# A change to a kernel

A Trainium2 kernel in raw Bass. Each change is traced through the code before it is run; then its result is given, and at the end why.

## The inputs

From the reference program:

~~~python
kernel_name = 'mk_adj_preln_d2_adj_r2_b007f1'
~~~

The reference program's inputs, by name, type and shape:

~~~text
x: float32 [64, 128, 128]
adj: float32 [128, 128]
L0_gnn_Wg0: float32 [128, 128]
L0_gnn_bg0: float32 [128]
L0_gnn_Wg1: float32 [128, 128]
L0_gnn_bg1: float32 [128]
L0_gnn_Wih: float32 [4, 512, 128]
L0_gnn_Whh: float32 [4, 512, 128]
L0_gnn_bih: float32 [4, 512]
L0_gnn_bhh: float32 [4, 512]
L1_gnn_W: float32 [3, 128, 128]
L1_gnn_bias: float32 [128]
~~~

## The kernel

This version passes the check below.

~~~python
from collections import namedtuple
from contextlib import ExitStack
import concourse.bass as bass
from concourse import mybir
F32 = mybir.dt.float32
F32R = mybir.dt.float32r
ALU = mybir.AluOpType
ACT = mybir.ActivationFunctionType
B, T, D = 64, 128, 128
G = 16
GROUPS = B // G
HB = G // 2
STREAMS = 2
PACK = 512 // T
QUARTERS = 4
HBANKS = HB // PACK
EPS = 1e-5
ADJ_PARTS = 3
I, F, C, O = range(4)
FIRST_STEP = (I, C, O)
LATER_STEP = (I, C, F, O)
F_READ = LATER_STEP.index(F) + 1
SKIPS = (1, 2, 3, 4)
def lstm_units():
    units = []
    for p in SKIPS:
        chunks = max(1, (T // p) * HB // 512)
        nw = (T // p) // chunks
        for c in range(chunks):
            for j in range(p):
                for s in range(STREAMS):
                    units.append((p, s, j, c * nw, nw, FIRST_STEP if j == 0 else LATER_STEP))
    return units
UNITS = lstm_units()
GATES_BEFORE = [sum(len(u[5]) for u in UNITS[:k]) for k in range(len(UNITS) + 1)]
GATES = GATES_BEFORE[-1]
STEPS_OF = [2 if u[5] == FIRST_STEP else 4 for u in UNITS]
STEPS_BEFORE = [sum(STEPS_OF[:k]) for k in range(len(UNITS) + 1)]
STEPS = STEPS_BEFORE[-1]
def last_unit(k, s):
    return next((n for n in range(k - 1, -1, -1) if UNITS[n][1] == s), None)
LAST_OF = [last_unit(len(UNITS), s) for s in range(STREAMS)]
ADJP, OUTP = "adj", "out"
Plan = namedtuple("Plan", [
    "at",
    "after_f",
    "chunks",
    "read_after",
    "read_ahead",
    "out_before",
])
def both(n):
    return (ADJP, n), (OUTP, n - 1)
START = {(1, 1): ((ADJP, 0),), (2, 0): both(1), (2, 1): both(2), (2, 2): both(3),
         (3, 0): both(4), (3, 1): both(5), (3, 2): both(6)}
STEADY = Plan(
    at={**START, (4, 0): both(7), (4, 1): both(8), (4, 2): both(9), (5, 0): both(10), (5, 1): ((OUTP, 10),),
        (7, 4): ((ADJP, 11),), (9, 0): both(12), (10, 1): ((OUTP, 12),),
        (13, 4): ((ADJP, 13),), (15, 0): both(14), (15, 2): both(15), (16, 1): ((OUTP, 15),)},
    after_f=(11, 13), chunks=((0, 3), (3, 3), (6, 3), (9, 2), (11, 2), (13, 3)),
    read_after={2: 0, 3: 1, 4: 2, 5: 3}, read_ahead={10: 4, 16: 5}, out_before={7: 4, 11: 5, 17: 6})
LATE = Plan(
    at={**START, (4, 0): ((OUTP, 6),), (7, 4): ((ADJP, 7),), (9, 0): both(8), (10, 1): ((OUTP, 8),),
        (13, 4): ((ADJP, 9),), (15, 0): both(10), (15, 2): both(11), (16, 1): ((OUTP, 11),)},
    after_f=(7, 9), chunks=((0, 3), (3, 3), (6, 1), (7, 2), (9, 3), (12, 4)),
    read_after={2: 0, 3: 1, 4: 2}, read_ahead={10: 3, 16: 4}, out_before={7: 3, 11: 4, 17: 5})
CHUNKS = len(STEADY.chunks)
TAIL = range(LATE.chunks[-1][0], G)
NORM_AT, SPLIT_AT = 0, 2
CELL_EARLY = (1, 2, 15)
def chunk_of(plan, n):
    c = next(c for c, (first, size) in enumerate(plan.chunks) if first <= n < first + size)
    return c, n == plan.chunks[c][0], n == sum(plan.chunks[c]) - 1
LN_STATS_AT = {4 + k: range(3 * k, min(3 * k + 3, G)) for k in range(6)}
LN_COMBINE_AT = 10
LN_APPLY_AT = {12 + k: (2 * k, 2 * k + 1) for k in range(G // 2)}
LN_RELU_AT = {15: 0, 19: 1}
def program(nc, x_tbd, adj_t, wg0, bg0_col, wg1, bg1, wih_t, whh_t, bih_t, bhh_t, w_l1, bias, out_tbd):
    with ExitStack() as ctx:
        def sb(name, shape, dt=F32):
            return ctx.enter_context(nc.sbuf_tensor(name, shape, dt))
        def sem(name):
            return ctx.enter_context(nc.semaphore(name))
        X = sb("X", [T, B, D])
        H0 = sb("H0", [T, G, D])
        H3 = sb("H3", [T, G, D])
        H3H = sb("H3H", [T, HB, D], F32R)
        H3L = sb("H3L", [T, HB, D], F32R)
        U = sb("U", [128, STREAMS, HB * T])
        Z = sb("Z", [128, STREAMS, HB * T])
        Y = sb("Y", [T, STREAMS, HB * D])
        UK = sb("UK", [128, 4, ADJ_PARTS * T])
        HH = sb("HH", [128, STREAMS, T, HB], F32R)
        HL = sb("HL", [128, STREAMS, T, HB], F32R)
        SH = sb("SH", [128, STREAMS, 512], F32R)
        SL = sb("SL", [128, STREAMS, 512], F32R)
        GT = sb("GT", [128, STREAMS, 4, 512])
        CS = sb("CS", [128, STREAMS, 512])
        IC = sb("IC", [128, STREAMS, 512])
        TC = sb("TC", [128, STREAMS, 512])
        HT = sb("HT", [128, STREAMS, 512])
        WI = sb("WI", [D, 4, 4 * D])
        WH = sb("WH", [D, 3, 4 * D])
        WIH = sb("WIH", [D, 4, 4 * D], F32R)
        WIL = sb("WIL", [D, 4, 4 * D], F32R)
        WHH = sb("WHH", [D, 3, 4 * D], F32R)
        WHL = sb("WHL", [D, 3, 4 * D], F32R)
        ADJ = sb("ADJ", [T, T])
        ADJ3 = sb("ADJ3", [T, ADJ_PARTS, T])
        ADJ3H = sb("ADJ3H", [T, ADJ_PARTS, T], F32R)
        ADJ3L = sb("ADJ3L", [T, ADJ_PARTS, T], F32R)
        WG0 = sb("WG0", [D, D])
        WG1 = sb("WG1", [D, D])
        WL1 = sb("WL1", [D, ADJ_PARTS, D])
        BG0 = sb("BG0", [D, 1])
        BG0T = sb("BG0T", [D, T])
        BG1 = sb("BG1", [T, D])
        BIAS = sb("BIAS", [T, D])
        BI = sb("BI", [D, 16])
        BH = sb("BH", [D, 16])
        BG = sb("BG", [D, 16])
        ONES = sb("ONES", [T, D])
        IDENT = sb("IDENT", [128, 128])
        IDENTR = sb("IDENTR", [128, 128], F32R)
        ST1 = sb("ST1", [T, G, 6])
        MINUS1 = sb("MINUS1", [T, G])
        SHIFT1 = sb("SHIFT1", [T, G])
        VE1 = sb("VE1", [T, G])
        RS1 = sb("RS1", [T, G])
        ST2 = sb("ST2", [T, G, 6])
        MINUS2 = sb("MINUS2", [T, G])
        SHIFT2 = sb("SHIFT2", [T, HB])
        LN = sb("LN", [T, 5, G])
        VE2 = sb("VE2", [T, G])
        RS2 = sb("RS2", [T, G])
        NHALF = sb("NHALF", [T, G])
        PS = ctx.enter_context(nc.psum_tensor("PS", [128, 8, 512], F32))
        x_quarter = [sem(f"x_quarter{q}") for q in range(QUARTERS)]
        x_rest = sem("x_rest")
        w_adj = sem("w_adj")
        w_gcn = sem("w_gcn")
        w_lstm = sem("w_lstm")
        w_late = sem("w_late")
        consts = sem("consts")
        split_w = sem("split_w")
        bias_ready = sem("bias_ready")
        rowsum_mm = sem("rowsum_mm")
        bn1 = sem("bn1")
        ln_step = sem("ln_step")
        var1 = sem("var1")
        rs1 = sem("rs1")
        shift1 = sem("shift1")
        norm1 = sem("norm1")
        h0_first = sem("h0_first")
        h0_ready = sem("h0_ready")
        u_mm = sem("u_mm")
        u_sb = sem("u_sb")
        z_mm = sem("z_mm")
        z_sb = sem("z_sb")
        h1_ready = sem("h1_ready")
        y_mm = sem("y_mm")
        y_sb = sem("y_sb")
        out_ready = sem("out_ready")
        v_mm = sem("v_mm")
        h_high = sem("h_high")
        h_low = sem("h_low")
        gate_mm = sem("gate_mm")
        gate_act = sem("gate_act")
        lstm_step = sem("lstm_step")
        cell_ready = sem("cell_ready")
        tanh_ready = sem("tanh_ready")
        h_out = sem("h_out")
        t_mm = sem("t_mm")
        x2_ready = sem("x2_ready")
        bn2 = sem("bn2")
        var2 = sem("var2")
        rs2 = sem("rs2")
        shift2 = sem("shift2")
        norm2 = sem("norm2")
        h3_first = sem("h3_first")
        h3_high = sem("h3_high")
        h3_second = sem("h3_second")
        xb_ready = sem("xb_ready")
        uk_mm = sem("uk_mm")
        uk_sb = sem("uk_sb")
        out_mm = sem("out_mm")
        stored = sem("stored")
        COMBINE = 5
        def bank(s, n):
            return PS[:, 4 * s + n, :]
        def as_batches(ap):
            return ap.rearrange("p (b t) -> p b t", b=PACK)
        def windows(h, s, p, j, w0, nw):
            first = p * w0 + j
            return h[:, s, first:first + p * (nw - 1) + 1:p, :]
        def wait_apart(eng, sem, count, met, met_count):
            count = count if isinstance(count, int) else eng.snap(count)
            eng.wait_ge(met, met_count)
            eng.wait_ge(sem, count)
        block = ctx.enter_context(nc.Block())
        @block.sync
        def _(sp):
            for q in range(QUARTERS):
                part = slice(q * G // QUARTERS, (q + 1) * G // QUARTERS)
                sp.dma_start(X[:, part, :], x_tbd[:, part, :]).then_inc(x_quarter[q], 16)
                if q == 0:
                    sp.dma_start(ADJ[:, :], adj_t).then_inc(w_adj, 16)
            sp.dma_start(WG0[:, :], wg0).then_inc(w_gcn, 16)
            sp.dma_start(BG0[:, :], bg0_col).then_inc(w_gcn, 16)
            sp.dma_start(WG1[:, :], wg1).then_inc(w_gcn, 16)
            sp.dma_start(BG1[:, :], bg1.rearrange("(a n) -> a n", a=1).broadcast_to([T, D])).then_inc(w_gcn, 16)
            sp.dma_start(BI[:, :], bih_t).then_inc(w_gcn, 16)
            sp.dma_start(BH[:, :], bhh_t).then_inc(w_gcn, 16)
            sp.dma_start(WI[:, :, :], wih_t).then_inc(w_lstm, 16)
            sp.dma_start(WH[:, :, :], whh_t).then_inc(w_lstm, 16)
            sp.dma_start(WL1[:, :, :], w_l1).then_inc(w_late, 16)
            sp.dma_start(BIAS[:, :], bias.rearrange("(a n) -> a n", a=1).broadcast_to([T, D])).then_inc(w_late, 16)
            for g in range(1, GROUPS):
                sp.dma_start(X[:, g * G:(g + 1) * G, :], x_tbd[:, g * G:(g + 1) * G, :]).then_inc(x_rest, 16)
            def store(i, plan):
                for c, (first, size) in enumerate(plan.chunks):
                    sp.wait_ge(out_ready, CHUNKS * i + c + 1)
                    part = bass.ds(i * G + first, size)
                    sp.dma_start(out_tbd[:, part, :], X[:, part, :]).then_inc(stored, 16)
            with sp.Fori(0, GROUPS - 2) as i:
                store(i, STEADY)
            store(GROUPS - 2, LATE)
            store(GROUPS - 1, STEADY)
            sp.wait_ge(stored, 16 * GROUPS * CHUNKS)
        @block.gpsimd
        def _(pool):
            pool.memset(ONES[:, :], 1.0).then_inc(consts, 1)
            pool.memset(NHALF[:, :], -0.5).then_inc(consts, 1)
            def rstd(ve, var, count, rs, done, lo, hi):
                pool.wait_ge(var, count)
                pool.tensor_tensor(rs[:, lo:hi], ve[:, lo:hi], NHALF[:, lo:hi], ALU.pow).then_inc(done, 1)
            pool.wait_ge(consts, 2)
            for q in range(QUARTERS):
                part = slice(q * G // QUARTERS, (q + 1) * G // QUARTERS)
                rstd(VE1, var1, 2 * q + 2, RS1, rs1, part.start, part.stop)
                pool.wait_ge(rs1, q + 1)
                pool.tensor_tensor(SHIFT1[:, part], MINUS1[:, part], RS1[:, part], ALU.mult).then_inc(shift1, 1)
            pool.wait_ge(w_lstm, 32)
            done = 0
            for p in range(4):
                pairs = [(WI[:, p, :], WIH[:, p, :], WIL[:, p, :])]
                if p:
                    pairs.append((WH[:, p - 1, :], WHH[:, p - 1, :], WHL[:, p - 1, :]))
                for w, high, low in pairs:
                    pool.tensor_copy(high, w).then_inc(split_w, 1)
                    done += 1
                    pool.wait_ge(split_w, done)
                    pool.tensor_tensor(low, w, high.bitcast(F32), ALU.subtract).then_inc(split_w, 1)
                    done += 1
            pool.memset(IDENT[:, :], 0.0).then_inc(consts, 1)
            pool.wait_ge(consts, 3)
            pool.affine_select(out=IDENT[:, :], in_=IDENT[:, :], compare_op=ALU.not_equal, fill=1.0,
                               base=0, pattern=[[-1, 128]], channel_multiplier=1).then_inc(consts, 1)
            pool.wait_ge(consts, 4)
            pool.tensor_copy(IDENTR[:, :], IDENT[:, :]).then_inc(consts, 1)
            pool.wait_ge(w_adj, 16)
            for k, (op, sign) in enumerate(((ALU.is_equal, 1), (ALU.is_gt, 1), (ALU.is_gt, -1))):
                pool.affine_select(out=ADJ3[:, k, :], in_=ADJ[:, :], compare_op=op, fill=0.0,
                                   base=0, pattern=[[-sign, T]], channel_multiplier=sign).then_inc(consts, 1)
            pool.wait_ge(consts, 8)
            pool.tensor_copy(ADJ3H[:, :, :], ADJ3[:, :, :]).then_inc(consts, 1)
            pool.wait_ge(consts, 9)
            pool.tensor_tensor(ADJ3L[:, :, :], ADJ3[:, :, :], ADJ3H[:, :, :].bitcast(F32),
                               ALU.subtract).then_inc(consts, 1)
            pool.wait_ge(w_late, 32)
            def group(i, more):
                if more:
                    rstd(VE1, var1, 2 * (QUARTERS + i + 1), RS1, rs1, 0, G)
                for s in range(STREAMS):
                    rstd(VE2, var2, 2 * STREAMS * i + 2 * s + 2, RS2, rs2, HB * s, HB * s + HB)
                    if s == 0:
                        pool.wait_ge(rs2, STREAMS * i + 1)
                        pool.tensor_tensor(SHIFT2[:, :], MINUS2[:, 0:HB], RS2[:, 0:HB], ALU.mult).then_inc(shift2, 1)
                for s in range(STREAMS):
                    if s == 0:
                        pool.wait_ge(h3_first, HB * i + HB)
                    else:
                        pool.wait_ge(norm2, HB * i + HB)
                    part = bass.ds(i * G + s * HB, HB)
                    pool.tensor_tensor(X[:, part, :], X[:, part, :],
                                       BIAS[:, :].unsqueeze(1).broadcast_to([T, HB, D]),
                                       ALU.add).then_inc(xb_ready, 1)
            with pool.Fori(0, GROUPS - 1) as i:
                group(i, True)
            group(GROUPS - 1, False)
        @block.tensor
        def _(pe):
            def graph_u(s, g):
                first = isinstance(g, int) and g == 0
                if not first:
                    pe.wait_ge(h0_ready, STREAMS * (g - 1) + s + 1)
                for n in range(HB):
                    if first:
                        pe.wait_ge(h0_first, HB * s + n + 1)
                    mm = pe.matmul(as_batches(bank(s, 2 + n // PACK))[:, n % PACK, :],
                                   H0[:, s * HB + n, :], ADJ[:, :], start=True, stop=True)
                    if n % PACK == PACK - 1:
                        mm.then_inc(u_mm, 1)
            def graph_z(s, g, after_transpose):
                for n in range(HBANKS):
                    pe.wait_ge(u_sb, 2 * HBANKS * g + s * HBANKS + n + 1)
                    if after_transpose:
                        pe.wait_ge(x2_ready, 2 * HBANKS * (g - 1) + s * HBANKS + n + 1)
                    pe.matmul(bank(s, n), WG0[:, :], U[:, s, 512 * n:512 * n + 512],
                              start=True, stop=True).then_inc(z_mm, 1)
            def graph_y(s, g):
                for n in range(HB):
                    if n % PACK == 0:
                        pe.wait_ge(h1_ready, 2 * HBANKS * g + s * HBANKS + n // PACK + 1)
                    mm = pe.matmul(as_batches(bank(s, 2 + n // PACK))[:, n % PACK, :],
                                   Z[:, s, T * n:T * n + T], WG1[:, :], start=True, stop=True)
                    if n % PACK == PACK - 1:
                        mm.then_inc(y_mm, 1)
            def graph_v(s, g):
                for n in range(HB):
                    if n % PACK == 0:
                        pe.wait_ge(y_sb, 2 * HBANKS * g + s * HBANKS + n // PACK + 1)
                    mm = pe.matmul(as_batches(bank(s, n // PACK))[:, n % PACK, :],
                                   Y[:, s, D * n:D * n + D], ADJ[:, :], start=True, stop=True)
                    if n % PACK == PACK - 1:
                        mm.then_inc(v_mm, 1)
            def unit(k, i, plan):
                p, s, j, w0, nw, gates = UNITS[k]
                prev = last_unit(k, s)
                n = nw * HB
                if prev is None:
                    pe.wait_ge(h_high, 2 * HBANKS * i + HBANKS * (s + 1))
                    pe.wait_ge(h_low, 2 * HBANKS * i + HBANKS * (s + 1))
                if s == 0 and j == 0 and w0 == 0 and isinstance(i, int) and i == 0:
                    pe.wait_ge(split_w, 4 * p - 2)
                if plan and k in plan.out_before:
                    pe.wait_ge(out_ready, CHUNKS * (i - 1) + plan.out_before[k])
                x_high, x_low = windows(HH, s, p, j, w0, nw), windows(HL, s, p, j, w0, nw)
                for m, q in enumerate(gates):
                    for what, b in plan.at.get((k, m), ()) if plan else ():
                        last_piece(what, b, i - 1, k, plan)
                    if j == 0 and p > 1 and m == 0:
                        pe.wait_ge(lstm_step, STEPS * i + STEPS_BEFORE[prev] + STEPS_OF[prev])
                    if prev is not None:
                        read = UNITS[prev][5].index(q) if q in UNITS[prev][5] else 0
                        pe.wait_ge(gate_act, GATES * i + GATES_BEFORE[prev] + read + 1)
                    dst = bank(s, q)[:, 0:n].rearrange("p (w b) -> p w b", b=HB)
                    cols = slice(q * D, q * D + D)
                    pe.matmul(dst, WIH[:, p - 1, cols], x_high, start=True, stop=False)
                    pe.matmul(dst, WIL[:, p - 1, cols], x_high, start=False, stop=False)
                    if j == 0 and p > 1 and m == 0:
                        pe.wait_ge(h_out, len(UNITS) * i + prev + 1)
                    mm = pe.matmul(dst, WIH[:, p - 1, cols], x_low, start=False, stop=(j == 0))
                    if j == 0:
                        mm.then_inc(gate_mm, 1)
                if j > 0:
                    pe.wait_ge(lstm_step, STEPS * i + STEPS_BEFORE[prev] + STEPS_OF[prev])
                    for q in gates:
                        dst = bank(s, q)[:, 0:n]
                        cols = slice(q * D, q * D + D)
                        pe.matmul(dst, WHH[:, p - 2, cols], SH[:, s, 0:n], start=False, stop=False)
                        pe.matmul(dst, WHL[:, p - 2, cols], SH[:, s, 0:n], start=False, stop=False)
                        if q == gates[0]:
                            pe.wait_ge(h_out, len(UNITS) * i + prev + 1)
                        pe.matmul(dst, WHH[:, p - 2, cols], SL[:, s, 0:n], start=False,
                                  stop=True).then_inc(gate_mm, 1)
                for what, b in plan.at.get((k, len(gates)), ()) if plan else ():
                    last_piece(what, b, i - 1, k, plan)
            def transpose_h(s, i):
                pe.wait_ge(lstm_step, STEPS * i + STEPS_BEFORE[LAST_OF[s] + 1])
                for n in range(HB):
                    dst = as_batches(bank(s, n // PACK))[:, n % PACK, :]
                    pe.matmul(dst, HH[:, s, :, n], IDENTR[:, :], start=True, stop=False)
                    if n == 0:
                        pe.wait_ge(h_out, len(UNITS) * i + LAST_OF[s] + 1)
                    mm = pe.matmul(dst, HL[:, s, :, n], IDENTR[:, :], start=False, stop=True)
                    if n % PACK == PACK - 1:
                        mm.then_inc(t_mm, 1)
            def last_uk(g, n, ps):
                if n < HB:
                    pe.wait_ge(h3_first, HB * g + n + 1)
                elif n == HB:
                    pe.wait_ge(h3_second, g + 1)
                dst = ps[:, 0:ADJ_PARTS * T]
                adj, adj_high, adj_low = (a[:, :, :].rearrange("p k t -> p (k t)") for a in (ADJ3, ADJ3H, ADJ3L))
                if n < HB:
                    pe.matmul(dst, H3[:, n, :], adj, start=True, stop=True).then_inc(uk_mm, 1)
                else:
                    pe.matmul(dst, H3H[:, n - HB, :], adj_high, start=True, stop=False)
                    pe.matmul(dst, H3H[:, n - HB, :], adj_low, start=False, stop=False)
                    pe.matmul(dst, H3L[:, n - HB, :], adj_high, start=False, stop=True).then_inc(uk_mm, 1)
            def last_out(g, n, ps, plan):
                c, first, last = chunk_of(plan, n)
                pe.wait_ge(uk_sb, G * g + n + 1)
                for k in range(ADJ_PARTS):
                    mm = pe.matmul(as_batches(ps)[:, n - plan.chunks[c][0], :], UK[:, n % 4, k * T:(k + 1) * T],
                                   WL1[:, k, :], start=(k == 0), stop=(k == ADJ_PARTS - 1))
                if last:
                    mm.then_inc(out_mm, 1)
            def last_piece(what, n, g, k, plan):
                c, first, last = chunk_of(plan, n)
                if what == ADJP:
                    if n in plan.after_f:
                        pe.wait_ge(gate_act, GATES * g + GATES + GATES_BEFORE[last_unit(k, 0)] + F_READ)
                    elif n:
                        pe.wait_ge(uk_sb, G * g + n)
                    last_uk(g, n, bank(0, F))
                else:
                    if n in plan.after_f:
                        pe.wait_ge(gate_act, GATES * g + GATES + GATES_BEFORE[last_unit(k, 1)] + F_READ)
                    elif first and n:
                        pe.wait_ge(out_ready, CHUNKS * g + c)
                    last_out(g, n, bank(1, F), plan)
            pe.wait_ge(w_adj, 16)
            graph_u(0, 0)
            pe.wait_ge(consts, 2)
            pe.matmul(bank(0, 0)[:, 0:T], ONES[:, :], ADJ[:, :], start=True, stop=True).then_inc(rowsum_mm, 1)
            graph_u(1, 0)
            pe.wait_ge(bias_ready, 2)
            pe.wait_ge(w_gcn, 6 * 16)
            for s in range(STREAMS):
                graph_z(s, 0, False)
            for s in range(STREAMS):
                graph_y(s, 0)
            for s in range(STREAMS):
                graph_v(s, 0)
            def units(i, plan):
                for k in range(len(UNITS)):
                    unit(k, i, plan)
            def next_graph(i):
                pe.wait_ge(gate_act, GATES * i + GATES_BEFORE[LAST_OF[0]] + len(LATER_STEP))
                graph_u(0, i + 1)
                transpose_h(0, i)
                pe.wait_ge(gate_act, GATES * i + GATES)
                graph_u(1, i + 1)
                transpose_h(1, i)
                graph_z(0, i + 1, True)
                graph_z(1, i + 1, True)
                for s in range(STREAMS):
                    graph_y(s, i + 1)
                for s in range(STREAMS):
                    graph_v(s, i + 1)
            units(0, None)
            pe.wait_ge(consts, 10)
            pe.wait_ge(w_late, 32)
            next_graph(0)
            with pe.Fori(1, GROUPS - 1) as i:
                units(i, STEADY)
                next_graph(i)
            i = GROUPS - 1
            units(i, LATE)
            ring = [bank(0, 2), bank(0, 3), bank(1, 2), bank(1, 3)]
            pe.wait_ge(gate_act, GATES * i + GATES_BEFORE[LAST_OF[0]] + len(LATER_STEP))
            last_uk(i - 1, TAIL[0], ring[0])
            transpose_h(0, i)
            last_uk(i - 1, TAIL[1], ring[1])
            pe.wait_ge(gate_act, GATES * i + GATES)
            last_uk(i - 1, TAIL[2], ring[2])
            last_out(i - 1, TAIL[0], ring[3], LATE)
            transpose_h(1, i)
            last_uk(i - 1, TAIL[3], ring[0])
            for n in TAIL[1:]:
                last_out(i - 1, n, ring[3], LATE)
            out_ring = [bank(0, 0), bank(0, 1), bank(1, 0), bank(1, 1)]
            lag = 2
            for n in range(G + lag):
                if n == 3:
                    pe.wait_ge(out_ready, CHUNKS * i)
                if n < G:
                    last_uk(i, n, ring[n % 4])
                if n >= lag:
                    c, first, last = chunk_of(STEADY, n - lag)
                    if first and c >= 4:
                        pe.wait_ge(out_ready, CHUNKS * i + c - 3)
                    last_out(i, n - lag, out_ring[c % 4], STEADY)
        @block.scalar
        def _(act):
            def relu_h0(s, g):
                act.wait_ge(norm1, G * (g - 1) + HB * (s + 1))
                part = H0[:, s * HB:(s + 1) * HB, :]
                act.activation(part, part, ACT.Relu).then_inc(h0_ready, 1)
            def copy_u(s, g):
                for n in range(HBANKS):
                    act.wait_ge(u_mm, 2 * HBANKS * g + s * HBANKS + n + 1)
                    act.activation(U[:, s, 512 * n:512 * n + 512], bank(s, 2 + n), ACT.Copy).then_inc(u_sb, 1)
            def relu_z(s, g):
                for n in range(HBANKS):
                    act.wait_ge(z_sb, 2 * HBANKS * g + s * HBANKS + n + 1)
                    part = Z[:, s, 512 * n:512 * n + 512]
                    act.activation(part, part, ACT.Relu).then_inc(h1_ready, 1)
            def high_h(s, g):
                for n in range(HBANKS):
                    act.wait_ge(v_mm, 2 * HBANKS * g + s * HBANKS + n + 1)
                    act.activation(HH[:, s, :, n * PACK:(n + 1) * PACK].rearrange("p t b -> p b t"),
                                   as_batches(bank(s, n)), ACT.Relu).then_inc(h_high, 1)
            def norm_relu_h3(i, batches):
                act.wait_ge(shift2, i + 1)
                for b in batches:
                    act.activation(H3[:, b, :], X[:, i * G + b, :], ACT.Relu,
                                   bias=SHIFT2[:, b:b + 1], scale=RS2[:, b:b + 1]).then_inc(h3_first, 1)
            def copy_uk(g, n, ps):
                act.wait_ge(uk_mm, G * g + n + 1)
                act.activation(UK[:, n % 4, :], ps[:, 0:ADJ_PARTS * T], ACT.Copy).then_inc(uk_sb, 1)
            act.wait_ge(consts, 2)
            act.activation(TC[:, 0, 0:G], NHALF[:, :], ACT.Sigmoid)
            for b in range(G):
                if b % (G // QUARTERS) == 0:
                    act.wait_ge(shift1, b // (G // QUARTERS) + 1)
                act.activation(H0[:, b, :], X[:, b, :], ACT.Relu, bias=SHIFT1[:, b:b + 1],
                               scale=RS1[:, b:b + 1]).then_inc(h0_first, 1)
            copy_u(0, 0)
            copy_u(1, 0)
            for part in (relu_z, high_h):
                part(0, 0)
                part(1, 0)
            act.wait_ge(bias_ready, 1)
            def unit(k, i, plan):
                p, s, j, w0, nw, gates = UNITS[k]
                prev = last_unit(k, s)
                n = nw * HB
                if p == 1 and prev is not None:
                    act.wait_ge(lstm_step, STEPS * i + STEPS_BEFORE[prev] + STEPS_OF[prev] - 1)
                for m, q in enumerate(gates):
                    for what, b in plan.at.get((k, m), ()) if plan else ():
                        if what == ADJP:
                            copy_uk(i - 1, b, bank(0, F))
                    act.wait_ge(gate_mm, GATES * i + GATES_BEFORE[k] + m + 1)
                    act.activation(GT[:, s, q, 0:n], bank(s, q)[:, 0:n],
                                   ACT.Tanh if q == C else ACT.Sigmoid,
                                   bias=BG[:, 4 * (p - 1) + q:4 * (p - 1) + q + 1]).then_inc(gate_act, 1)
                for what, b in plan.at.get((k, len(gates)), ()) if plan else ():
                    if what == ADJP:
                        copy_uk(i - 1, b, bank(0, F))
                if plan is LATE and k == len(UNITS) - 1:
                    copy_uk(i - 1, TAIL[0], bank(0, 2))
                act.wait_ge(cell_ready, len(UNITS) * i + k + 1)
                act.activation(TC[:, s, 0:n], CS[:, s, 0:n], ACT.Tanh).then_inc(tanh_ready, 1)
            def units(i, more, plan):
                for k in range(len(UNITS)):
                    unit(k, i, plan)
                    if more and k in LN_RELU_AT:
                        relu_h0(LN_RELU_AT[k], i + 1)
            def next_graph(i):
                for part in (copy_u, relu_z):
                    part(0, i + 1)
                    part(1, i + 1)
                norm_relu_h3(i, range(HB))
                high_h(0, i + 1)
                high_h(1, i + 1)
            units(0, True, None)
            next_graph(0)
            with act.Fori(1, GROUPS - 1) as i:
                units(i, True, STEADY)
                next_graph(i)
            i = GROUPS - 1
            units(i, False, LATE)
            ring = [bank(0, 2), bank(0, 3), bank(1, 2), bank(1, 3)]
            for n in TAIL[1:]:
                copy_uk(i - 1, n, ring[(n - TAIL[0]) % 3])
            ahead = 3
            norm_relu_h3(i, range(ahead))
            for n in range(G):
                if n + ahead < HB:
                    norm_relu_h3(i, [n + ahead])
                copy_uk(i, n, ring[n % 4])
        @block.vector
        def _(dve):
            def stats1(g, batches):
                for b in batches:
                    dve.bn_stats(ST1[:, b, :], X[:, g * G + b, :]).then_inc(bn1, 1)
            def combine(st, done, count, before, minus, ve, var, lo, hi):
                diff, total, spread, square, both = (LN[:, n, lo:hi] for n in range(5))
                dve.wait_ge(done, count)
                dve.tensor_tensor(diff, st[:, lo:hi, 1], st[:, lo:hi, 4], ALU.subtract).then_inc(ln_step, 1)
                dve.tensor_tensor(total, st[:, lo:hi, 1], st[:, lo:hi, 4], ALU.add).then_inc(ln_step, 1)
                dve.tensor_tensor(spread, st[:, lo:hi, 2], st[:, lo:hi, 5], ALU.add).then_inc(ln_step, 1)
                dve.wait_ge(ln_step, before + 1)
                dve.tensor_tensor(square, diff, diff, ALU.mult).then_inc(ln_step, 1)
                dve.wait_ge(ln_step, before + 2)
                dve.tensor_scalar(minus[:, lo:hi], total, -0.5, None, ALU.mult).then_inc(var, 1)
                dve.wait_ge(ln_step, before + 4)
                dve.scalar_tensor_tensor(out=both, in0=square, scalar=D / 4, in1=spread,
                                         op0=ALU.mult, op1=ALU.add).then_inc(ln_step, 1)
                dve.wait_ge(ln_step, before + 5)
                dve.tensor_scalar(ve[:, lo:hi], both, 1 / D, EPS, ALU.mult, ALU.add).then_inc(var, 1)
            def norm_h0(g, ready, batches):
                dve.wait_ge(rs1, ready)
                for b in batches:
                    dve.tensor_scalar(H0[:, b, :], X[:, g * G + b, :], MINUS1[:, b:b + 1], RS1[:, b:b + 1],
                                      ALU.add, ALU.mult).then_inc(norm1, 1)
            def bias_z(s, g):
                for n in range(HBANKS):
                    dve.wait_ge(z_mm, 2 * HBANKS * g + s * HBANKS + n + 1)
                    dve.tensor_tensor(as_batches(Z[:, s, 512 * n:512 * n + 512]), as_batches(bank(s, n)),
                                      BG0T[:, :].unsqueeze(1).broadcast_to([128, PACK, T]),
                                      ALU.add).then_inc(z_sb, 1)
            def bias_y(s, g):
                for n in range(HBANKS):
                    dve.wait_ge(y_mm, 2 * HBANKS * g + s * HBANKS + n + 1)
                    dve.tensor_tensor(as_batches(Y[:, s, 512 * n:512 * n + 512]), as_batches(bank(s, 2 + n)),
                                      BG1[:, :].unsqueeze(1).broadcast_to([128, PACK, D]),
                                      ALU.add).then_inc(y_sb, 1)
            def low_h(s, g):
                for n in range(HBANKS):
                    dve.wait_ge(h_high, 2 * HBANKS * g + s * HBANKS + n + 1)
                    part = slice(n * PACK, (n + 1) * PACK)
                    dve.scalar_tensor_tensor(out=HL[:, s, :, part].rearrange("p t b -> p b t"),
                                             in0=as_batches(bank(s, n)), scalar=0.0,
                                             in1=HH[:, s, :, part].rearrange("p t b -> p b t").bitcast(F32),
                                             op0=ALU.max, op1=ALU.subtract).then_inc(h_low, 1)
            def unit_cell(k, i):
                p, s, j, w0, nw, gates = UNITS[k]
                n = nw * HB
                done = GATES * i + GATES_BEFORE[k]
                steps = STEPS * i + STEPS_BEFORE[k]
                dve.wait_ge(gate_act, done + 2)
                if j == 0:
                    dve.tensor_tensor(CS[:, s, 0:n], GT[:, s, I, 0:n], GT[:, s, C, 0:n],
                                      ALU.mult).then_inc(cell_ready, 1)
                    return
                dve.tensor_tensor(IC[:, s, 0:n], GT[:, s, I, 0:n], GT[:, s, C, 0:n],
                                  ALU.mult).then_inc(lstm_step, 1)
                dve.wait_ge(gate_act, done + 3)
                dve.tensor_tensor(CS[:, s, 0:n], GT[:, s, F, 0:n], CS[:, s, 0:n],
                                  ALU.mult).then_inc(lstm_step, 1)
                dve.wait_ge(lstm_step, steps + 2)
                dve.tensor_tensor(CS[:, s, 0:n], IC[:, s, 0:n], CS[:, s, 0:n],
                                  ALU.add).then_inc(cell_ready, 1)
            def hidden_parts(k):
                p, s, j, w0, nw, gates = UNITS[k]
                n = nw * HB
                if j == p - 1:
                    return (windows(HH, s, p, j, w0, nw), windows(HL, s, p, j, w0, nw),
                            HT[:, s, 0:n].rearrange("p (w b) -> p w b", b=HB))
                return SH[:, s, 0:n], SL[:, s, 0:n], HT[:, s, 0:n]
            def unit_hidden(k, i):
                p, s, j, w0, nw, gates = UNITS[k]
                n = nw * HB
                steps = STEPS * i + STEPS_BEFORE[k] + STEPS_OF[k]
                high, low, full = hidden_parts(k)
                dve.wait_ge(tanh_ready, len(UNITS) * i + k + 1)
                dve.tensor_tensor(HT[:, s, 0:n], GT[:, s, O, 0:n], TC[:, s, 0:n],
                                  ALU.mult).then_inc(lstm_step, 1)
                dve.wait_ge(lstm_step, steps - 1)
                dve.tensor_copy(high, full).then_inc(lstm_step, 1)
            def unit_low(k, i):
                high, low, full = hidden_parts(k)
                dve.wait_ge(lstm_step, STEPS * i + STEPS_BEFORE[k] + STEPS_OF[k])
                dve.tensor_tensor(low, full, high.bitcast(F32), ALU.subtract).then_inc(h_out, 1)
            def add_x(s, i):
                for n in range(HBANKS):
                    dve.wait_ge(t_mm, 2 * HBANKS * i + s * HBANKS + n + 1)
                    part = bass.ds(i * G + s * HB + n * PACK, PACK)
                    dve.tensor_tensor(X[:, part, :], as_batches(bank(s, n)), X[:, part, :],
                                      ALU.add).then_inc(x2_ready, 1)
            def stats2(s, i):
                wait_apart(dve, x2_ready, 2 * HBANKS * i + HBANKS * (s + 1), x_quarter[0], 16)
                for b in range(s * HB, s * HB + HB):
                    dve.bn_stats(ST2[:, b, :], X[:, i * G + b, :]).then_inc(bn2, 1)
            def combine2(s, i, more):
                combine(ST2, bn2, G * i + HB * (s + 1), COMBINE * (QUARTERS + 3 * i + s + (1 if more else 0)),
                        MINUS2, VE2, var2, s * HB, s * HB + HB)
            def norm_h3(i):
                dve.wait_ge(rs2, STREAMS * i + 2)
                for b in range(HB, G):
                    dve.tensor_scalar(H3[:, b, :], X[:, i * G + b, :], MINUS2[:, b:b + 1], RS2[:, b:b + 1],
                                      ALU.add, ALU.mult).then_inc(norm2, 1)
            def split_h3(i):
                wait_apart(dve, norm2, HB * i + HB, x_quarter[0], 16)
                dve.tensor_scalar(H3H[:, :, :], H3[:, HB:G, :], 0.0, None, ALU.max).then_inc(h3_high, 1)
                wait_apart(dve, h3_high, i + 1, x_quarter[0], 16)
                dve.scalar_tensor_tensor(out=H3L[:, :, :], in0=H3[:, HB:G, :], scalar=0.0,
                                         in1=H3H[:, :, :].bitcast(F32),
                                         op0=ALU.max, op1=ALU.subtract).then_inc(h3_second, 1)
            def add_out(g, c, ps, plan):
                first, size = plan.chunks[c]
                dve.wait_ge(out_mm, CHUNKS * g + c + 1)
                dve.wait_ge(xb_ready, STREAMS * g + (first + size - 1) // HB + 1)
                part = bass.ds(g * G + first, size)
                dve.tensor_tensor(X[:, part, :], as_batches(ps)[:, 0:size, :], X[:, part, :],
                                  ALU.add).then_inc(out_ready, 1)
            for q in range(QUARTERS):
                lo, hi = q * G // QUARTERS, (q + 1) * G // QUARTERS
                dve.wait_ge(x_quarter[q], 16)
                stats1(0, range(lo, hi))
                combine(ST1, bn1, hi, COMBINE * q, MINUS1, VE1, var1, lo, hi)
            dve.wait_ge(w_gcn, 6 * 16)
            dve.tensor_tensor(BG[:, :], BI[:, :], BH[:, :], ALU.add).then_inc(bias_ready, 1)
            dve.wait_ge(rowsum_mm, 1)
            dve.tensor_scalar(BG0T[:, :], bank(0, 0)[:, 0:T], BG0[:, 0:1], None, ALU.mult).then_inc(bias_ready, 1)
            dve.wait_ge(bias_ready, 2)
            for part in (bias_z, bias_y, low_h):
                part(0, 0)
                part(1, 0)
            dve.wait_ge(x_rest, 16 * (GROUPS - 1))
            def units(i, more, plan):
                for k in range(len(UNITS)):
                    if plan and k in plan.read_ahead:
                        add_out(i - 1, plan.read_ahead[k], bank(1, F), plan)
                    if k not in CELL_EARLY:
                        unit_cell(k, i)
                    if plan and k in plan.read_after:
                        add_out(i - 1, plan.read_after[k], bank(1, F), plan)
                    if more and k in LN_STATS_AT:
                        stats1(i + 1, LN_STATS_AT[k])
                    if more and k == LN_COMBINE_AT:
                        combine(ST1, bn1, G * i + 2 * G, COMBINE * (QUARTERS + 3 * i),
                                MINUS1, VE1, var1, 0, G)
                    if more and k in LN_APPLY_AT:
                        norm_h0(i + 1, QUARTERS + i + 1, LN_APPLY_AT[k])
                    unit_hidden(k, i)
                    if k + 1 in CELL_EARLY:
                        unit_cell(k + 1, i)
                    unit_low(k, i)
                    if plan and k == NORM_AT:
                        norm_h3(i - 1)
                    if plan and k == SPLIT_AT:
                        split_h3(i - 1)
            def next_graph(i):
                add_x(0, i)
                stats2(0, i)
                add_x(1, i)
                bias_z(0, i + 1)
                combine2(0, i, True)
                bias_z(1, i + 1)
                bias_y(0, i + 1)
                bias_y(1, i + 1)
                stats2(1, i)
                low_h(0, i + 1)
                combine2(1, i, True)
                low_h(1, i + 1)
            units(0, True, None)
            next_graph(0)
            with dve.Fori(1, GROUPS - 1) as i:
                units(i, True, STEADY)
                next_graph(i)
            i = GROUPS - 1
            units(i, False, LATE)
            add_x(0, i)
            stats2(0, i)
            combine2(0, i, False)
            add_x(1, i)
            stats2(1, i)
            combine2(1, i, False)
            add_out(i - 1, CHUNKS - 1, bank(1, 3), LATE)
            norm_h3(i)
            split_h3(i)
            out_ring = [bank(0, 0), bank(0, 1), bank(1, 0), bank(1, 1)]
            for c in range(CHUNKS):
                add_out(i, c, out_ring[c % 4], STEADY)
def kernel(**inputs):
    import numpy as np
    import concourse.bacc as bacc
    from concourse import mybir as _mybir
    from concourse.bass_utils import run_bass_kernel_spmd
    a = {k: np.asarray(v) for k, v in inputs.items()}
    def gates_t(w):
        return w.transpose(2, 0, 1)
    laid_out = {
        "x_tbd": a["x"].transpose(1, 0, 2),
        "adj_t": a["adj"].T,
        "wg0": a["L0_gnn_Wg0"],
        "bg0_col": a["L0_gnn_bg0"].reshape(D, 1),
        "wg1": a["L0_gnn_Wg1"],
        "bg1": a["L0_gnn_bg1"],
        "wih_t": gates_t(a["L0_gnn_Wih"]),
        "whh_t": gates_t(a["L0_gnn_Whh"][1:]),
        "bih_t": a["L0_gnn_bih"].reshape(16, D).T,
        "bhh_t": a["L0_gnn_bhh"].reshape(16, D).T,
        "w_l1": a["L1_gnn_W"].transpose(1, 0, 2),
        "bias": a["L1_gnn_bias"],
    }
    nc = bacc.Bacc("TRN2", target_bir_lowering=False, num_devices=1)
    arrays, args = {}, []
    for name, v in laid_out.items():
        v = np.ascontiguousarray(v)
        arrays[name] = v
        args.append(nc.dram_tensor(name, v.shape, _mybir.dt.from_np(v.dtype), kind="ExternalInput").ap())
    args.append(nc.dram_tensor("out_tbd", (T, B, D), _mybir.dt.float32, kind="ExternalOutput").ap())
    program(nc, *args)
    r = run_bass_kernel_spmd(nc, [arrays], core_ids=[0])
    return np.ascontiguousarray(r.results[0]["out_tbd"].transpose(1, 0, 2))
~~~

## The check

Each version is built for the chip and then run in the instruction-level simulator with its race detector on. The run must end, and the outputs must be finite and agree with the reference within bounds. A version can fail by a data race, a semaphore race, a deadlock, NaN or inf, wrong values, a read of memory that it has not written, or a refusal by the build. The simulator fills memory that was never written with NaN and refuses most reads of bytes that still belong to an earlier tile.

## Change 1, to the kernel above

~~~diff
--- before.py
+++ after.py
@@ -114,6 +114,8 @@
         WL1 = sb("WL1", [D, ADJ_PARTS, D])
         BG0 = sb("BG0", [D, 1])
         BG0T = sb("BG0T", [D, T])
+        FLOOR0 = sb("FLOOR0", [D, T])
+        YBIAS = sb("YBIAS", [T, D])
         BG1 = sb("BG1", [T, D])
         BIAS = sb("BIAS", [T, D])
         BI = sb("BI", [D, 16])
@@ -145,6 +147,7 @@
         split_w = sem("split_w")
         bias_ready = sem("bias_ready")
         rowsum_mm = sem("rowsum_mm")
+        ybias_mm = sem("ybias_mm")
         bn1 = sem("bn1")
         ln_step = sem("ln_step")
         var1 = sem("var1")
@@ -157,7 +160,6 @@
         u_sb = sem("u_sb")
         z_mm = sem("z_mm")
         z_sb = sem("z_sb")
-        h1_ready = sem("h1_ready")
         y_mm = sem("y_mm")
         y_sb = sem("y_sb")
         out_ready = sem("out_ready")
@@ -311,7 +313,7 @@
             def graph_y(s, g):
                 for n in range(HB):
                     if n % PACK == 0:
-                        pe.wait_ge(h1_ready, 2 * HBANKS * g + s * HBANKS + n // PACK + 1)
+                        pe.wait_ge(z_sb, 2 * HBANKS * g + s * HBANKS + n // PACK + 1)
                     mm = pe.matmul(as_batches(bank(s, 2 + n // PACK))[:, n % PACK, :],
                                    Z[:, s, T * n:T * n + T], WG1[:, :], start=True, stop=True)
                     if n % PACK == PACK - 1:
@@ -418,8 +420,10 @@
             graph_u(1, 0)
             pe.wait_ge(bias_ready, 2)
             pe.wait_ge(w_gcn, 6 * 16)
-            for s in range(STREAMS):
-                graph_z(s, 0, False)
+            pe.matmul(bank(1, 0)[:, 0:D], BG0T[:, :], WG1[:, :], start=True, stop=True).then_inc(ybias_mm, 1)
+            graph_z(0, 0, False)
+            pe.wait_ge(bias_ready, 4)
+            graph_z(1, 0, False)
             for s in range(STREAMS):
                 graph_y(s, 0)
             for s in range(STREAMS):
@@ -483,11 +487,6 @@
                 for n in range(HBANKS):
                     act.wait_ge(u_mm, 2 * HBANKS * g + s * HBANKS + n + 1)
                     act.activation(U[:, s, 512 * n:512 * n + 512], bank(s, 2 + n), ACT.Copy).then_inc(u_sb, 1)
-            def relu_z(s, g):
-                for n in range(HBANKS):
-                    act.wait_ge(z_sb, 2 * HBANKS * g + s * HBANKS + n + 1)
-                    part = Z[:, s, 512 * n:512 * n + 512]
-                    act.activation(part, part, ACT.Relu).then_inc(h1_ready, 1)
             def high_h(s, g):
                 for n in range(HBANKS):
                     act.wait_ge(v_mm, 2 * HBANKS * g + s * HBANKS + n + 1)
@@ -510,9 +509,8 @@
                                scale=RS1[:, b:b + 1]).then_inc(h0_first, 1)
             copy_u(0, 0)
             copy_u(1, 0)
-            for part in (relu_z, high_h):
-                part(0, 0)
-                part(1, 0)
+            high_h(0, 0)
+            high_h(1, 0)
             act.wait_ge(bias_ready, 1)
             def unit(k, i, plan):
                 p, s, j, w0, nw, gates = UNITS[k]
@@ -541,9 +539,8 @@
                     if more and k in LN_RELU_AT:
                         relu_h0(LN_RELU_AT[k], i + 1)
             def next_graph(i):
-                for part in (copy_u, relu_z):
-                    part(0, i + 1)
-                    part(1, i + 1)
+                copy_u(0, i + 1)
+                copy_u(1, i + 1)
                 norm_relu_h3(i, range(HB))
                 high_h(0, i + 1)
                 high_h(1, i + 1)
@@ -592,13 +589,13 @@
                 for n in range(HBANKS):
                     dve.wait_ge(z_mm, 2 * HBANKS * g + s * HBANKS + n + 1)
                     dve.tensor_tensor(as_batches(Z[:, s, 512 * n:512 * n + 512]), as_batches(bank(s, n)),
-                                      BG0T[:, :].unsqueeze(1).broadcast_to([128, PACK, T]),
-                                      ALU.add).then_inc(z_sb, 1)
+                                      FLOOR0[:, :].unsqueeze(1).broadcast_to([128, PACK, T]),
+                                      ALU.max).then_inc(z_sb, 1)
             def bias_y(s, g):
                 for n in range(HBANKS):
                     dve.wait_ge(y_mm, 2 * HBANKS * g + s * HBANKS + n + 1)
                     dve.tensor_tensor(as_batches(Y[:, s, 512 * n:512 * n + 512]), as_batches(bank(s, 2 + n)),
-                                      BG1[:, :].unsqueeze(1).broadcast_to([128, PACK, D]),
+                                      YBIAS[:, :].unsqueeze(1).broadcast_to([128, PACK, D]),
                                       ALU.add).then_inc(y_sb, 1)
             def low_h(s, g):
                 for n in range(HBANKS):
@@ -688,7 +685,11 @@
             dve.tensor_tensor(BG[:, :], BI[:, :], BH[:, :], ALU.add).then_inc(bias_ready, 1)
             dve.wait_ge(rowsum_mm, 1)
             dve.tensor_scalar(BG0T[:, :], bank(0, 0)[:, 0:T], BG0[:, 0:1], None, ALU.mult).then_inc(bias_ready, 1)
-            dve.wait_ge(bias_ready, 2)
+            dve.tensor_scalar(FLOOR0[:, :], bank(0, 0)[:, 0:T], BG0[:, 0:1], -1.0,
+                              ALU.mult, ALU.mult).then_inc(bias_ready, 1)
+            dve.wait_ge(ybias_mm, 1)
+            dve.tensor_tensor(YBIAS[:, :], bank(1, 0)[:, 0:D], BG1[:, :], ALU.add).then_inc(bias_ready, 1)
+            dve.wait_ge(bias_ready, 4)
             for part in (bias_z, bias_y, low_h):
                 part(0, 0)
                 part(1, 0)
~~~

### Trace

1. The diff, in order.
 - SBUF: adds `FLOOR0` [D, T] and `YBIAS` [T, D], 512 bytes per partition each.
 - Semaphores: adds `ybias_mm` and removes `h1_ready`.
 - `graph_y`: waits on `z_sb` in place of `h1_ready`, with the same count expression.
 - PE prologue: a new matmul into `bank(1, 0)[:, 0:D]` from `BG0T` and `WG1`, then `graph_z(0, 0, False)`, a wait for `bias_ready` 4, and `graph_z(1, 0, False)`.
 - ACT: removes `relu_z` from the prologue and from `next_graph`.
 - DVE `bias_z`: `ALU.max` with `FLOOR0` in place of an add of `BG0T`.
 - DVE `bias_y`: adds `YBIAS` in place of `BG1`.
 - DVE prologue: a `FLOOR0` write reading `bank(0, 0)` and `BG0`, a wait on `ybias_mm`, a `YBIAS` write reading `bank(1, 0)`, and a wait for `bias_ready` 4.

2. Space. Large buffers: X 32768, H0 and H3 16384, H3H and H3L 8192, U, Z and Y 24576, UK 6144, HH and HL 16384, SH and SL 8192, GT 16384, CS to HT 16384, LSTM weights 43008, in all 188416 bytes. The small ones add roughly 13 KB with the new 1024. The Trainium skill's SBUF page gives about 208 KiB usable, so roughly 10 KB remains. Space closes.

3. Arithmetic. The old value was relu(z + b), with b in `BG0T`. The new one is max(z, -b) = relu(z + b) - b. The lost term is b.T @ WG1, and `pe.matmul(bank(1, 0)[:, 0:D], BG0T[:, :], WG1[:, :]` computes lhsT.T @ rhs, which is exactly that [T, D] term. `YBIAS` adds `BG1` to it. `FLOOR0` is rowsum × `BG0` × -1, which is -b. The algebra is right for every group, and the layouts match: [D, T] for Z and [T, D] for Y.

4. New operands. `FLOOR0` takes one PSUM tensor, a [P, 1] SBUF pointer and an immediate. `YBIAS` takes one PSUM and one SBUF tensor. In `bias_z` the bank is PSUM and `FLOOR0` is SBUF. Each DVE instruction has at most one PSUM tensor input. The new matmul writes 128 fp32 columns of one bank with start and stop. All legal.

5. First reads of the new names. DVE waits for `bias_ready` 4 before `bias_z(0, 0)`. The four increments are `BG` 1, `BG0T` 2, `FLOOR0` 3 and `YBIAS` 4, all from DVE. So both new buffers are written before any read. `BG1` and `BG0` arrive under DVE's `w_gcn` wait of 96. `WG1` is covered by PE's `w_gcn` wait ahead of the new matmul, and `BG0T` by `bias_ready` 2. Closed.

6. Can the prologue lock up? DVE waits for `ybias_mm` 1. PE raises it after `bias_ready` 2 and `w_gcn` 96, neither of which needs that DVE wait. PE then runs `graph_z(0)`, whose waits are `u_sb` 1 and 2 from ACT. It next waits for `bias_ready` 4, which DVE reaches once `ybias_mm` is 1. There is no cycle.

7. `bank(1, 0)`. PE writes it with the ybias matmul, DVE reads it after `dve.wait_ge(ybias_mm, 1)`, and `graph_z(1, 0, False)` rewrites it after `pe.wait_ge(bias_ready, 4)`. Both directions are ordered.

8. `bank(0, 0)`. PE writes the row sums there and raises `rowsum_mm`. DVE waits for 1, then reads `bank(0, 0)[:, 0:T]` twice: for `BG0T`, raising `bias_ready` to 2, and for `FLOOR0`, raising it to 3. Does the PE rewrite wait for the second read? `graph_z(0, 0, False)` at n = 0 issues `pe.matmul(bank(s, n), WG0[:, :], U[:, s, 512 * n:512 * n + 512]`, with s = 0 and n = 0, covering columns 0 to 511 of `bank(0, 0)`.

9. The waits before that matmul are `bias_ready` 2, `w_gcn` 96 and `u_sb` 1.
 - `bias_ready` 2 proves only that the `BG0T` read has ended. The `FLOOR0` read is issued after it, and its completion is value 3.
 - `w_gcn` comes from DMA.
 - `u_sb` 1 comes from ACT's `copy_u`, which waits on `u_mm` and runs after the `h0_first` activations. Those depend on statistics that DVE made earlier, and nothing there includes `FLOOR0`.
 - The ybias matmul ahead of it waits for the same `bias_ready` 2 and adds no edge from `FLOOR0`.
 - `pe.wait_ge(bias_ready, 4)` comes after `graph_z(0, 0, False)`, so it cannot order this write.

10. Could the opposite order supply an edge, the write preceding the read? DVE's only wait before `FLOOR0` is `rowsum_mm` 1, so no. The DVE read and the PE write share bytes 0 to 511 per partition in all four quadrants of one bank, and nothing orders them. The Trainium skill's PSUM page also says that a TensorE write and a VectorE read in one bank × quadrant must be guarded by a semaphore, since the hardware does not arbitrate. The delay of the ybias matmul may often let the read finish first, but that is timing, not an order.

11. Removed `relu_z` waits. `graph_y` at g = 0, s = 1, n = 4 waits for `z_sb` 4, the fourth `bias_z` write. At g = 1, s = 0, n = 0 it waits for 5. At g = 3, s = 1, n = 4 the count is 16. Each matches DVE's order of two banks per stream.

12. Did ACT rely on the lost `z_sb` wait? In `next_graph`, `norm_relu_h3` writes H3 after `shift2`. The last PE reads of H3's first half are followed by `copy_uk` waits on `uk_mm` in ACT's own stream. `high_h` overwrites `HH` after `v_mm`, which follows `y_sb` and hence DVE's earlier reads. `copy_u` rewrites U after `u_mm` of the next group, behind the earlier `graph_z` on PE. These close.

13. Z reuse. `bias_z` for g + 1 waits for `z_mm`, whose matmuls follow `graph_y` of g on PE. The Trainium skill's TensorE page says that MATMULs complete in program order, so the old reads of Z are done. Closed.

14. Weighing. Algebra, counts, space and the steady loops hold. One fault remains, in the prologue: the `FLOOR0` read of `bank(0, 0)` is unordered with the first `graph_z(0, 0, False)` matmul, because PE waits only for `bias_ready` 2. The missing order is in the code on every schedule, so a race detector is expected to report a data race there. Should the detector count only accesses that overlap in time, the version might slip through.

Verdict before the run: it fails with a data race (chance of passing: 6 in 100).

### Result

The version failed with a data race.

~~~text
PsumBankConflict: PSUM bank conflict (core 0): PE WRITE(PS) and the earlier DVE READ(PS) both use PSUM bank 0, partitions 0-31, and nothing orders them: the earlier instruction is DVE instruction #47 and engine PE is only synchronized with DVE instructions through #46.
Prior Instruction I-4033 : DVE TensorScalarPtr out=[dt.float32@FLOOR0_set:[[128, 128], [1, 128]]] in=[dt.float32@PS_set:[[4096, 128], [1, 128]], dt.float32@BG0_set:[[1, 128], [1, 1]], -1] op0=AluOpType.mult reverse0=False op1=AluOpType.mult reverse1=False apply_transpose=False is_tensor_scalar_addr=False is_scalar_tensor_tensor=False is_tensor_tensor_scan=False negate_second_output=False  update:S[bias_ready]++1
Current Instruction I-339 :  PE Matmult wait:S[u_sb]>=1 out=[dt.float32@PS_set:[[4096, 128], [1, 512]]] in=[dt.float32@U_set:[[2048, 128], [1, 512]], dt.float32@WG0_set:[[128, 128], [1, 128]]] start_tensor_calc=True stop_tensor_calc=True tile_size=(128, 128) tile_position=(0, 0)  update:S[z_mm]++1
~~~

## Trying a fix

Step 9 found this: the unordered DVE read #47 fills `FLOOR0`; the PE write waiting for `u_sb` 1 is `graph_z(0, 0, False)`. Synchronization through #46, likely `BG0T`, matches `bias_ready` 2. Raising that wait to 3 covers the read without awaiting `YBIAS`, which needs `ybias_mm`.

~~~diff
--- before.py
+++ after.py
@@ -419,5 +419,5 @@
             pe.matmul(bank(0, 0)[:, 0:T], ONES[:, :], ADJ[:, :], start=True, stop=True).then_inc(rowsum_mm, 1)
             graph_u(1, 0)
-            pe.wait_ge(bias_ready, 2)
+            pe.wait_ge(bias_ready, 3)
             pe.wait_ge(w_gcn, 6 * 16)
             pe.matmul(bank(1, 0)[:, 0:D], BG0T[:, :], WG1[:, :], start=True, stop=True).then_inc(ybias_mm, 1)
~~~

Value 3 is the completion of the `FLOOR0` read, so every later PE write to `bank(0, 0)` follows it. DVE reaches 3 after `w_gcn` and `rowsum_mm`, both independent of this wait, so no cycle appears; increment 4 needs `ybias_mm` and comes after the wait. `bank(1, 0)` keeps its own wait for 4. No space is added. The remaining risk is an order lost with `relu_z` that the first fault hid, but `v_mm` and the `u_sb` waits appear to cover it. Chance of passing: 92 in 100.

The patched version passed the check.

The run confirms the cause on the check; the patched version was not run on a chip. The patch cures the fault but adds slightly more order than needed: the ybias matmul, which of DVE's results needs only `BG0T` at value 2 and writes another bank, now also waits for `FLOOR0`, so their overlap is given up. Leaving the first wait at 2 and adding a wait for 3 just before `graph_z(0, 0, False)` would keep it. All of change 1 remains.

## Why change 1 failed

Before the change, the `BG0T` instruction was the last reader of the row sums in `bank(0, 0)`, so the wait for 2 was enough.

The deciding rule comes from the Trainium skill's PSUM page: a TensorE write and a VectorE read in one bank × quadrant must be guarded by a semaphore. An overlap raises an error and mostly gives the reader wrong data, so the chip could give wrong results.

The trace in hindsight. The verdict before the run was right; steps 8 and 9 decided it.

Step 2 holds: its figures sum to 188416 bytes, and the small buffers add 13604 with the new 1024, so about 10,800 of about 212,800 bytes remain. Step 10 is false as worded in "DVE's only wait before `FLOOR0` is `rowsum_mm` 1": DVE also waits there for `w_gcn` 96 and, earlier, for `x_quarter`, `bn1` and `ln_step`. `rowsum_mm` is the only one of these that PE raises, which is all that the argument needs. Step 9's list of waits is short in the same way: PE also waits earlier for `w_adj`, `h0_first` and `consts`, and none of these counts depends on the `FLOOR0` read, so its conclusion stands.

The try's "likely `BG0T`" for the instruction before `FLOOR0` is borne out by a count. Each of the four quarters issues 4 statistics and 7 combining instructions, 44 in all; `BG` is then 45, `BG0T` 46 and `FLOOR0` 47.

Both versions were built and run, which agrees with step 2. The patched version's pass supports steps 3 and 11.

To carry over. When a change adds another access of a PSUM bank after the instruction whose semaphore value releases that bank, check that the next access by another engine to the same bank and quadrants is ordered after the added one too, by its own increment or by any other that follows its completion; the old increment does not cover it.
